# A change to a kernel

A Trainium2 kernel in raw Bass for eight cores. Each change is traced through the code before it is run; then its result is given, and at the end why.

## The inputs

From the reference program:

~~~python
kernel_name = 'mk_seq_postln_d1_jaxref_4096_18357c'
def setup_inputs(seed: int = 0):
    np.random.seed(seed)
    _w = jnp.asarray
    def _L0_attn_setup():
        import jax, jax.numpy as jnp
        import numpy as np
        NUM_HEADS = 32
        NUM_KV_HEADS = 8
        HEAD_DIM = 128
        HIDDEN = 4096
        BLOCK_SIZE = 16
        NUM_BLOCKS = 512
        BLOCKS_PER_REQ = 256
        B, S = (1, 2048)
        ROPE_BASE = 10000.0
        def _rope_cos_sin(seq_len, dim, dtype):
            inv_freq = 1.0 / ROPE_BASE ** (jnp.arange(0, dim, 2, dtype=jnp.float32) / dim)
            t = jnp.arange(seq_len, dtype=jnp.float32)
            freqs = jnp.outer(t, inv_freq)
            emb = jnp.concatenate([freqs, freqs], -1)
            return (jnp.cos(emb).astype(dtype), jnp.sin(emb).astype(dtype))
        def _rotate_half(x):
            d = x.shape[-1] // 2
            return jnp.concatenate([-x[..., d:], x[..., :d]], axis=-1)
        key = jax.random.key(seed)
        ks = jax.random.split(key, 6)
        sc = 0.02
        return {'hidden_states': jax.random.normal(ks[0], (B, S, HIDDEN), jnp.float32), 'k_cache': jax.random.normal(ks[1], (NUM_BLOCKS, NUM_KV_HEADS, BLOCK_SIZE, HEAD_DIM), jnp.float32), 'v_cache': jax.random.normal(ks[2], (NUM_BLOCKS, NUM_KV_HEADS, BLOCK_SIZE, HEAD_DIM), jnp.float32), 'Wq': jax.random.normal(ks[3], (HIDDEN, HIDDEN), jnp.float32) * sc, 'Wo': jax.random.normal(ks[4], (HIDDEN, HIDDEN), jnp.float32) * sc, 'block_table': jax.random.randint(ks[5], (BLOCKS_PER_REQ,), 0, NUM_BLOCKS, jnp.int32)}
    _L0_attn_in = _L0_attn_setup()
    def _L0_ffn_setup():
        import jax, jax.numpy as jnp
        import numpy as np
        UNITS = 4096
        INPUT_SIZE = 4096
        COMPRESSED = INPUT_SIZE * UNITS // 8
        key = jax.random.key(seed)
        k1, k2 = jax.random.split(key)
        x = jax.random.normal(k1, (2, 4096, INPUT_SIZE), dtype=jnp.float32)
        kernel = jax.random.randint(k2, (COMPRESSED,), -1, 2, dtype=jnp.int32).astype(jnp.int8)
        return {'x': x, 'kernel': kernel}
    _L0_ffn_in = _L0_ffn_setup()
    _d = {
        "L0_attn_hidden_states": _L0_attn_in["hidden_states"],
        "L0_attn_k_cache": _L0_attn_in["k_cache"],
        "L0_attn_v_cache": _L0_attn_in["v_cache"],
        "L0_attn_Wq": _L0_attn_in["Wq"],
        "L0_attn_Wo": _L0_attn_in["Wo"],
        "L0_attn_block_table": _L0_attn_in["block_table"],
        "L0_ffn_kernel": _L0_ffn_in["kernel"],
    }
    _x0 = _d["L0_attn_hidden_states"]
    _d["L0_attn_hidden_states"] = jax.random.normal(jax.random.fold_in(jax.random.key(seed), 1), (4, 4096, 4096), dtype=_x0.dtype)
    del _x0
    return _d
~~~

## The kernel

This version passes the check below. Lines that stand in the diff are not repeated here, as marked.

~~~python
import contextlib
import numpy as np
import ml_dtypes
import concourse.bass as bass
import concourse.mybir as mybir
from concourse.bass import IndirectOffsetOnAxis
from concourse.bass_utils import run_bass_kernel_spmd
F32 = mybir.dt.float32
BF16 = mybir.dt.bfloat16
I32 = mybir.dt.int32
I8 = mybir.dt.int8
AF = mybir.ActivationFunctionType
ALU = mybir.AluOpType
NCORES = 8
T = 2048
D = 4096
NH = 32
HD = 128
NKV = 8
NBLK, BS, NSEL = 512, 16, 256
HT = T // 2
NSTEP = 16
# ... lines 23 to 29 stand in the diff
EPS = 1e-5
SEQ = 4096
_NC_CACHE = None
def _host_tables(core):
    inv_freq = (np.float32(1.0) /
                np.power(np.float32(10000.0),
                         np.arange(0, HD, 2, dtype=np.float32) / np.float32(HD)))
    t = np.arange(SEQ, dtype=np.float32)
    freqs = np.outer(t, inv_freq).astype(np.float32)
    emb = np.concatenate([freqs, freqs], -1)
    cos = np.cos(emb).astype(np.float32)
    sin = np.sin(emb).astype(np.float32)
    off = (core % 2) * T
    cosT = np.ascontiguousarray(cos[off:off + T].T)
    sinT = np.ascontiguousarray(sin[off:off + T].T)
    sinT[64:] = -sinT[64:]
    return cosT.astype(ml_dtypes.bfloat16), sinT.astype(ml_dtypes.bfloat16)
def _staged_order():
    pro = ([("x", i) for i in range(4)] + [("wq", 0)] + [("x", i) for i in range(4, 8)]
           + [("wq", 1), ("k", 0), ("wq", 2)])
    heads = [[] for _ in range(64)]
    heads[0] = [("wq", 3), ("wq", 4)]
    heads[1] = [("k", 1), ("wq", 5)]
    heads[2] = [("wq", 6), ("wq", 7)]
    heads[3] = [("wq", 8), ("wq", 9)]
    for hd in range(4, 27):
        if hd % 4 == 1:
            heads[hd].append(("k", hd // 4 + 1))
            continue
        if hd % 4 == 2:
            heads[hd].append(("wq", hd + 5))
        if hd + 6 < 32:
            heads[hd].append(("wq", hd + 6))
    heads[28] = [("x", 8), ("x", 9)]
    heads[29] = [("x", 10), ("x", 11), ("x", 12)]
    heads[30] = [("x", 13), ("x", 14), ("x", 15), ("k", 8)]
    for hd in range(32, 64):
        heads[hd].append(("wo", hd - 32))
        if hd % 4 == 1 and hd // 4 + 1 < NSTEP:
            heads[hd].append(("k", hd // 4 + 1))
    return pro, heads
PRO, HEADS = _staged_order()
ITEM = {it: k for k, it in enumerate(PRO + [it for one in HEADS for it in one])}
STAGED = {}
_seen = [0, 0]
for _it, _k in ITEM.items():
    _seen[_k % 2] += 32 if _it[0] == "k" else 16
    STAGED[_it] = _seen[_k % 2]
def _moved(it):
    return 16 * (ITEM[it] // 2 + 1)
def _proj(u):
    if u >= 0 and u % NU == 1:
        u += 1
    if u < 992:
        return min(2048, 96 + 2 * (u + 1) + min(96, max(0, u - 31)))
    if u < 1024:
        return 2048 + 3 * (u - 991)
    return min(4096, 2144 + 2 * (u - 1023))
ROTATE = {}
for _u in range(UNITS):
    for _t in range(_proj(_u - 1) // 32, _proj(_u) // 32):
        ROTATE.setdefault(_u + 1, []).append(_t)
NV = 16
def _added(u):
    hd, j = divmod(u, NU)
    return NV * hd + max(1, j // 2)
def _sum_bank(hd, half):
# ... lines 97 to 116 stand in the diff
    def slot(it):
        return m.stg[ITEM[it] % 2]
    def transpose(it, out):
        e.wait_ge(m.d_stg[ITEM[it] % 2], STAGED[it])
        e.dma_start(out=out, in_=slot(it), transpose=True).then_inc(m.d_tr[ITEM[it] % 2], 16)
    def x_block(i):
        if i == 8:
            e.wait_ge(m.p_a, 64)
        o = (i % 8) * 128
        transpose(("x", i), m.xT.rearrange("p (c t) -> p c t", t=HT)[:, :, o:o + 128])
    def wq_block(n):
        if n >= 2:
            e.wait_ge(m.p_a, 2 * n - 2)
            e.wait_ge(m.d_wst[n % 2], 16 * min(n // 2, 16))
        if n < 32:
            transpose(("wq", n), m.wqT[n % 2].rearrange("p (c o) -> p c o", o=128))
        else:
            e.dma_start(out=m.wqT[n % 2], in_=m.wqTs[n - 32, :, :]).then_inc(m.d_wl[n % 2], 16)
    def wq_store(n):
        e.wait_ge(m.d_tr[ITEM["wq", n] % 2], _moved(("wq", n)))
        e.dma_start(out=m.wqTs[n, :, :], in_=m.wqT[n % 2]).then_inc(m.d_wst[n % 2], 16)
    def k_block(s):
        if s >= 2:
            e.wait_ge(m.p_s, 128 * (s - 1))
        transpose(("k", s), m.K[s % 2].rearrange("p (c q) -> p c q", q=128))
    def wo_block(i):
        if i:
            e.wait_ge(m.d_wos, 16 * i)
        transpose(("wo", i), m.wor.rearrange("p (c o) -> p c o", o=128))
    def wo_store(i):
        e.wait_ge(m.d_tr[ITEM["wo", i] % 2], _moved(("wo", i)))
        e.dma_start(out=m.woTs[i, :, :], in_=m.wor).then_inc(m.d_wos, 16)
    def cx_store(hd):
        s, h = divmod(hd, 4)
        head = (s % 8) * 4 + h
        t0 = (s // 8) * HT
        e.wait_ge(m.v_cx, hd + 1)
        e.dma_start(out=m.ctx_s[head, :, t0:t0 + HT], in_=m.ctxn[hd % 2]
                    ).then_inc(m.d_cx[hd % 2], 16)
    def tables(half):
        if half:
            e.wait_ge(m.v_ro, 64)
# ... lines 159 to 204 stand in the diff
    e.dma_start(out=m.konst[:, :], in_=m.konst_c).then_inc(m.d_const, 16)
    tables(0)
    for i in range(4):
        x_block(i)
    wq_block(0)
    for i in range(4, 8):
        x_block(i)
    wq_block(1)
    k_block(0)
    wq_store(0)
    wq_block(2)
    wq_store(1)
    wq_store(2)
    for hd in range(64):
        if hd < 28 and hd != 2:
            n = hd + 3 if hd == 0 else hd + 3 if hd == 1 else hd + 4
            wq_block(n)
            wq_store(n)
        if hd == 2:
            wq_block(5)
            wq_store(5)
        if hd in (28, 29):
            wq_block(hd + 4)
        if hd == 32:
            wq_block(34)
        if hd == 29:
            for i in range(8, 11):
                x_block(i)
            tables(1)
        if hd == 30:
            x_block(12)
            x_block(13)
        if hd:
            cx_store(hd - 1)
        if hd == 2:
            wq_block(6)
            wq_store(6)
        if hd == 29:
            x_block(11)
        if hd == 30:
            x_block(14)
            x_block(15)
        if 32 <= hd < 61:
            wq_block(hd + 3)
        if hd == 30:
            k_block(8)
        elif hd % 4 == 1 and hd // 4 + 1 < NSTEP and hd != 29:
            k_block(hd // 4 + 1)
        if hd >= 32:
            if hd > 32:
                wo_store(hd - 33)
            wo_block(hd - 32)
        if hd == 62:
            wo_load(0)
            wo_load(1)
# ... lines 260 to 291 stand in the diff
        kind, i = it
        if k >= 2:
            e.wait_ge(m.d_tr[k % 2], 16 * (k // 2))
        if kind != "k":
            src = {"x": m.x_in, "wq": m.wq_in, "wo": m.wo_in}[kind]
            e.dma_start(out=m.stg[k % 2], in_=src[i * 128:(i + 1) * 128, :]
                        ).then_inc(m.d_stg[k % 2], 16)
            return
        hk = i % NKV
        if i == 0:
            e.wait_ge(m.v_idx, 16)
        for b in range(2):
            e.indirect_dma_start(m.stg[k % 2][:, b * 2048:(b + 1) * 2048], None,
                                 m.kc_in.rearrange("b h r d -> (b h) (r d)"),
                                 IndirectOffsetOnAxis(m.idxh[:, b * 8 + hk:b * 8 + hk + 1], 0)
                                 ).then_inc(m.d_stg[k % 2], 16)
        if i >= 2:
            e.wait_ge(m.p_ctx, 128 * (i - 1))
        for b in range(2):
            e.indirect_dma_start(m.V[i % 2][:, b * 2048:(b + 1) * 2048], None,
# ... lines 312 to 326 stand in the diff
    sums_in = {6: 0, 7: 0}
    sums = 0
    def bank(b, n=512):
        return PA[:, b * 512:b * 512 + n]
    def project(k):
        a, c = divmod(k, 32)
        n, tt = divmod(a, 2)
        b = 6 + a % 2
        if c == 0:
            if tt == 0:
                if n < 32:
                    e.wait_ge(m.d_tr[ITEM["wq", n] % 2], _moved(("wq", n)))
                else:
                    e.wait_ge(m.d_wl[n % 2], 16 * ((n - 32) // 2 + 1))
            if n % 32 == 0:
                x0 = n // 4 + tt * 4
                for x in range(x0, x0 + 4):
                    e.wait_ge(m.d_tr[ITEM["x", x] % 2], _moved(("x", x)))
            if a >= 2:
                e.wait_ge(m.v_ro, a - 1)
            if sums_in[b]:
                e.wait_ge(m.a_sr, sums_in[b])
            in_bank[b] = a
        mm = e.matmul(bank(b), m.wqT[n % 2][:, c * 128:(c + 1) * 128],
                      m.xT[:, c * HT + tt * 512:c * HT + tt * 512 + 512],
                      start=(c == 0), stop=(c == 31))
        if c == 31:
            mm.then_inc(m.p_a, 1)
    def scores(u):
        s = u // 128
        hd, j = divmod(u, NU)
        if u % 128 == 0:
            e.wait_ge(m.d_tr[ITEM["k", s] % 2], _moved(("k", s)))
        if j == 0:
            e.wait_ge(m.v_q, 2 * hd + 2)
        if u >= 2:
            e.wait_ge(m.a_e, u - 1)
        kc = m.K[s % 2][:, j * 128:(j + 1) * 128]
        b = (u % 2) * 2
        q = m.qT[:, (hd % 4) * HT:(hd % 4 + 1) * HT]
        e.matmul(bank(b), kc, q[:, 0:512], start=True, stop=True)
        e.matmul(bank(b + 1), kc, q[:, 512:HT], start=True, stop=True
                 ).then_inc(m.p_s, 1)
    def context(u):
        s = u // 128
        hd, j = divmod(u, NU)
        if u % 128 == 0:
            e.wait_ge(m.d_v[s % 2], 32 * (s // 2 + 1))
        e.wait_ge(m.a_e, u + 1)
        if j == 0 and hd:
            e.wait_ge(m.a_cx, hd)
        vc = m.V[s % 2][:, j * 128:(j + 1) * 128]
        E = m.E[u % 14]
        e.matmul(bank(4), vc, E[:, 0:512], start=(j == 0), stop=(j == 31))
        e.matmul(bank(5), vc, E[:, 512:1024], start=(j == 0), stop=(j == 31)
                 ).then_inc(m.p_ctx, 1)
    def head_sums(hd, half):
        nonlocal sums
        b = _sum_bank(hd, half)
        e.wait_ge(m.v_acc, NV * (hd + 1))
        if in_bank[b] is not None:
            e.wait_ge(m.v_ro, in_bank[b] + 1)
        if sums_in[b]:
            e.wait_ge(m.a_sr, sums_in[b])
        sums += 1
        sums_in[b] = sums
# ... lines 393 to 429 stand in the diff
    e.wait_ge(m.d_const, 48)
    scores(0)
    for u in range(UNITS):
        hd, j = divmod(u, NU)
        if u + 1 < UNITS:
            scores(u + 1)
        if j == 0 and hd:
            context(u - 1)
        elif j == 2:
            context(u - 2)
            context(u - 1)
        elif j >= 3:
            context(u - 1)
        if hd and j in (9, 11):
            head_sums(hd - 1, j // 11)
        for k in range(_proj(u - 1), _proj(u)):
            project(k)
# ... lines 447 to 464 stand in the diff
        e.wait_ge(m.p_ctx, NU * (hd + 1))
        if hd:
            e.wait_ge(m.v_cx, hd)
        e.copy(m.cxf, PA[:, 2048:3072]).then_inc(m.a_cx, 1)
    def sums_row(hd, half):
        b = _sum_bank(hd, half)
        e.wait_ge(m.p_sum, 2 * hd + half + 1)
        if hd:
            e.wait_ge(m.v_cx, hd)
        e.copy(m.rcp[0:1, half * 512:(half + 1) * 512], PA[0:1, b * 512:b * 512 + 512]
               ).then_inc(m.a_sr, 1)
    def row_out(hd):
        e.wait_ge(m.a_sr, 2 * hd + 2)
        e.dma_start(out=m.sum_s[hd % 2:hd % 2 + 1, :], in_=m.rcp[0:1, :]).then_inc(m.d_r0, 16)
    def row_in(hd):
        e.wait_ge(m.d_r0, 16 * (hd + 1))
        e.dma_start(out=m.scol[:, :], in_=m.sum_s[hd % 2, :].rearrange("(p i) -> p i", i=8)
                    ).then_inc(m.d_r1, 16)
    def inverse_out(hd):
        e.wait_ge(m.v_rec, hd + 1)
        e.dma_start(out=m.inv_s[hd % 2, :].rearrange("(p i) -> p i", i=8), in_=m.rcol[:, :]
                    ).then_inc(m.d_r2, 16)
    def inverse_in(hd):
# ... lines 488 to 501 stand in the diff
        e.wait_ge(m.p_s, u + 1)
        if u >= 14:
            e.wait_ge(m.p_ctx, u - 13)
            e.wait_ge(m.v_acc, _added(u - 14))
        b = (u % 2) * 1024
        e.activation(m.E[u % 14], PA[:, b:b + 1024], AF.Exp, m.konst[:, 0:1], SCALE
                     ).then_inc(m.a_e, 1)
        if not hd:
            continue
        if j == 1:
            evacuate(hd - 1)
        if j in (10, 12):
            sums_row(hd - 1, j // 12)
        if j == 13:
            row_out(hd - 1)
        if j == 15:
            row_in(hd - 1)
        if j == 20:
            inverse_out(hd - 1)
        if j == 23:
            inverse_in(hd - 1)
    evacuate(63)
    sums_row(63, 0)
    sums_row(63, 1)
    row_out(63)
# ... lines 527 to 540 stand in the diff
    def rotate(a):
        b = 6 + a % 2
        t0 = (a % 2) * 512
        ps = PA[:, b * 512:b * 512 + 512]
        e.wait_ge(m.d_cs, 32 * (a // 64 + 1))
        e.wait_ge(m.p_a, a + 1)
        if a:
            e.wait_ge(m.v_q, a)
        e.tensor_mul(m.t1[0:64, :], ps[64:128, :], m.sin[64:128, t0:t0 + 512])
        e.tensor_mul(m.t1[64:128, :], ps[0:64, :], m.sin[0:64, t0:t0 + 512])
        e.tensor_mul(m.t2, ps, m.cos[:, t0:t0 + 512]).then_inc(m.v_ro, 1)
        n = a // 2
        o = (n % 4) * HT + t0
        if n >= 4 and t0 == 0:
            e.wait_ge(m.p_s, NU * (n - 3))
        e.wait_ge(m.v_ro, a + 1)
        e.tensor_add(m.qT[:, o:o + 512], m.t1, m.t2).then_inc(m.v_q, 1)
    def add_pair(hd, g):
        E = m.E2[(hd * 16 + g) % 7]
        e.wait_ge(m.a_e, hd * NU + 2 * g + 2)
        if g == 1:
            if hd:
                e.wait_ge(m.v_acc, NV * hd)
            e.tensor_add(m.acc2, m.E2[(hd * 16) % 7], E).then_inc(m.v_acc, 1)
        else:
            e.wait_ge(m.v_acc, NV * hd + g - 1)
            e.tensor_add(m.acc2, m.acc2, E).then_inc(m.v_acc, 1)
    def halves(hd):
        if hd:
            e.wait_ge(m.p_sum, 2 * hd)
        e.wait_ge(m.v_acc, NV * hd + NV - 1)
        e.tensor_add(m.acc, m.acc2[:, 0:1024], m.acc2[:, 1024:2048]).then_inc(m.v_acc, 1)
    def normalize(hd):
        e.wait_ge(m.a_cx, hd + 1)
        e.wait_ge(m.d_r3, 16 * (hd + 1))
        if hd >= 2:
            e.wait_ge(m.d_cx[hd % 2], 16 * (hd // 2))
        e.tensor_mul(m.ctxn[hd % 2], m.cxf, m.rcp).then_inc(m.v_cx, 1)
    def invert(hd):
        e.wait_ge(m.d_r1, 16 * (hd + 1))
        if hd:
            e.wait_ge(m.d_r2, 16 * hd)
        e.reciprocal(m.rcol[:, :], m.scol[:, :]).then_inc(m.v_rec, 1)
    def step():
# ... lines 585 to 634 stand in the diff
            e.tensor_scalar(m.idxh[:, b * 8 + hk:b * 8 + hk + 1], m.idx[:, b:b + 1], 8, hk,
                            op0=ALU.mult, op1=ALU.add).then_inc(m.v_idx, 1)
    for a in range(3):
        rotate(a)
    for u in range(UNITS):
        hd, j = divmod(u, NU)
        if j % 2 and j >= 3:
            add_pair(hd, j // 2)
        if j == 31:
# ... lines 644 to 688 stand in the diff
    def dram(name, shape, dtype, kind="Internal"):
        return nc.dram_tensor(name, shape, dtype, kind=kind).ap()
    m.x_in = dram("x_in", [T, D], F32, "ExternalInput")
    m.wq_in = dram("wq_in", [D, D], F32, "ExternalInput")
    m.wo_in = dram("wo_in", [D, D], F32, "ExternalInput")
    m.kc_in = dram("kc_in", [NBLK, NKV, BS, HD], F32, "ExternalInput")
    m.vc_in = dram("vc_in", [NBLK, NKV, BS, HD], F32, "ExternalInput")
    m.bt_in = dram("bt_in", [NSEL], I32, "ExternalInput")
    m.fk_in = dram("fk_in", [512, D], I8, "ExternalInput")
    m.cos_in = dram("cos_in", [HD, T], BF16, "ExternalInput")
    m.sin_in = dram("sin_in", [HD, T], BF16, "ExternalInput")
    m.y_out = dram("y_out", [T, D], F32, "ExternalOutput")
    m.wqTs = dram("wqT_s", [32, 128, 4096], BF16)
    m.woTs = dram("woT_s", [32, 128, 4096], BF16)
    m.ctx_s = dram("ctx_s", [NH, HD, T], BF16)
    m.sum_s = dram("sum_s", [2, HT], F32)
    m.inv_s = dram("inv_s", [2, HT], F32)
    m.ones_c = nc.inline_tensor(np.ones((128, 1), dtype=np.float32), name="ones_c").ap()
    m.konst_c = nc.inline_tensor(
        np.tile(np.array([[-CSHIFT, EPS, 0.0, 0.0]], dtype=np.float32), (128, 1)),
        name="konst_c").ap()
    base = (nc.sbuf_base + 63) // 64 * 64
    def at(name, off, cols, dtype):
        return nc.alloc_sbuf_tensor_at(name, [128, cols], dtype, offset=base + off)[:, :]
    m.xT = at("xT", 0, 32768, BF16)
    m.qT = at("qT", 65536, 4096, BF16)
    m.E2 = [at(f"E{k}", 73728 + 4096 * k if k < 6 else 176128, 2048, BF16) for k in range(7)]
    m.E = [m.E2[k // 2][:, k % 2 * 1024:(k % 2 + 1) * 1024] for k in range(14)]
    m.K = [at(f"K{k}", 98304 + 8192 * k, 4096, BF16) for k in range(2)]
    m.V = [at(f"V{k}", 114688 + 8192 * k, 4096, BF16) for k in range(2)]
    m.wqT = [at(f"wqT{k}", 131072 + 8192 * k, 4096, BF16) for k in range(2)]
    m.stg = [at(f"stg{k}", 147456 + 8192 * k, 4096, BF16) for k in range(2)]
    m.acc2 = at("acc2", 163840, 2048, F32)
    m.acc = at("acc", 172032, 1024, F32)
    m.rcp = at("rcp", 180224, 1024, F32)
    m.cxf = at("cxf", 184320, 1024, F32)
    m.ctxn = [at(f"ctxn{k}", 188416 + 2048 * k, 1024, BF16) for k in range(2)]
    m.t1 = at("ta", 192512, 512, F32)
    m.t2 = at("tb", 194560, 512, F32)
    m.cos = at("cos", 196608, 1024, BF16)
# ... lines 729 to 750 stand in the diff
        m.d_const, m.d_cs, m.d_wos, m.d_fk = s["d_const"], s["d_cs"], s["d_wos"], s["d_fk"]
        m.d_stg = [s["d_stg0"], s["d_stg1"]]
        m.d_tr = [s["d_tr0"], s["d_tr1"]]
        m.d_v = [s["d_v0"], s["d_v1"]]
        m.d_wst = [s["d_wst0"], s["d_wst1"]]
# ... lines 756 to 773 stand in the diff
                sync_program(e, m)
            @block.gpsimd
            def _(e):
                gpsimd_program(e, m)
            @block.tensor
            def _(e):
                tensor_program(e, m)
            @block.vector
            def _(e):
                vector_program(e, m)
            @block.scalar
            def _(e):
                scalar_program(e, m)
    return nc
def _get_nc():
    global _NC_CACHE
    if _NC_CACHE is None:
        _NC_CACHE = build_nc()
    return _NC_CACHE
def kernel(L0_attn_hidden_states, L0_attn_k_cache, L0_attn_v_cache,
           L0_attn_Wq, L0_attn_Wo, L0_attn_block_table, L0_ffn_kernel):
    x = np.ascontiguousarray(np.asarray(L0_attn_hidden_states, dtype=np.float32)
                             .reshape(16384, D))
    wq = np.ascontiguousarray(np.asarray(L0_attn_Wq, dtype=np.float32))
    wo = np.ascontiguousarray(np.asarray(L0_attn_Wo, dtype=np.float32))
    kc = np.ascontiguousarray(np.asarray(L0_attn_k_cache, dtype=np.float32))
    vc = np.ascontiguousarray(np.asarray(L0_attn_v_cache, dtype=np.float32))
    bt = np.ascontiguousarray(np.asarray(L0_attn_block_table, dtype=np.int32))
    fk = np.ascontiguousarray(np.asarray(L0_ffn_kernel, dtype=np.int8).reshape(512, D))
    nc = _get_nc()
    in_maps = []
    for c in range(NCORES):
        cosT, sinT = _host_tables(c)
        in_maps.append({
            "x_in": np.ascontiguousarray(x[c * T:(c + 1) * T]),
            "wq_in": wq, "wo_in": wo, "kc_in": kc, "vc_in": vc,
            "bt_in": bt, "fk_in": fk,
            "cos_in": cosT, "sin_in": sinT,
        })
    res = run_bass_kernel_spmd(nc, in_maps, core_ids=list(range(NCORES)))
    out = np.concatenate([np.asarray(r["y_out"]) for r in res.results], axis=0)
    return out.reshape(4, 4096, 4096)
if __name__ == "__main__":
    build_nc()
    print("build ok")
~~~

## The check

Each version is built for the chip and then run in the instruction-level simulator with its race detector on. The run must end, and the outputs must be finite and agree with the reference within bounds. A version can fail by a data race, a semaphore race, a deadlock, NaN or inf, wrong values, a read of memory that it has not written, or a refusal by the build. The simulator fills memory that was never written with NaN and refuses most reads of bytes that still belong to an earlier tile.

## Change 1, to the kernel above

~~~diff
--- before.py
+++ after.py
@@ -23,7 +23,6 @@
 NU = 32
 UNITS = NSTEP * 4 * NU
 NROW = T // 128
-NG = 4
 NOB = 16
 SCALE = float(np.float32(1.0) / np.float32(np.sqrt(np.float32(128.0))))
 CSHIFT = 10.0
@@ -97,20 +96,39 @@
     if hd == 63:
         return 7 - half
     return 7 - (_proj((hd + 1) * NU + (9, 11)[half] - 1) // 32) % 2
-def _std(row, second):
-    if row < 12:
-        return 2 * row + second + 1
-    return 24 + 4 * ((row - 12) // 2) + 2 * second + row % 2 + 1
+START = (0, 0, 2, 4, 16, 18, 22, 24, 32, 34, 38, 40, 48, 50, 54, 56)
+NPOS = START[-1] + NOB
+TILES = [(q, row) for q in range(NPOS) for row in range(NROW) if START[row] <= q < START[row] + NOB]
+LAST = [TILES.index((START[row] + NOB - 1, row)) for row in range(NROW)]
+PASSED = [0]
+for _q in range(NPOS):
+    PASSED.append(PASSED[-1] + sum(q == _q for q, _ in TILES))
+BEHIND = {"first": 0, "fold": 2, "ffn0": 6, "add0": 7, "ffn1": 8, "add1": 9, "second": 11}
+STAGES = {}
+FOLDED = []
+_at = -6
+for _row in range(NROW):
+    _at = max(LAST[_row], _at + 6)
+    FOLDED.append(_at + 5)
+    for _name, _d in BEHIND.items():
+        STAGES.setdefault(_at + _d, []).append((_name, _row))
+NTILE = max(STAGES) + 1
+MOMENTS = {}
+for _w in range(NTILE):
+    for _name, _row in STAGES.get(_w, ()):
+        if _name in ("first", "add1"):
+            MOMENTS[_name, _row] = len(MOMENTS) + 1
 class _Mem:
     pass
 SEMS = (
     "d_const", "d_stg0", "d_stg1", "d_tr0", "d_tr1", "d_v0", "d_v1", "d_cs",
     "d_wst0", "d_wst1", "d_wl0", "d_wl1", "d_wos", "d_wb0", "d_wb1", "d_cx0", "d_cx1",
-    "d_ct0", "d_ct1", "d_ct2", "d_ct3", "d_z0", "d_z1", "d_xs0", "d_xs1", "d_y0", "d_y1",
-    "d_fk", "d_r0", "d_r1", "d_r2", "d_r3",
+    "d_ct0", "d_ct1", "d_ct2", "d_ct3", "d_ct4", "d_z0", "d_z1", "d_z2", "d_z3", "d_z4", "d_z5",
+    "d_xs", "d_y0", "d_y1", "d_y2", "d_y3", "d_y4", "d_y5", "d_fk",
+    "d_r0", "d_r1", "d_r2", "d_r3",
     "p_a", "p_s", "p_ctx", "p_sum", "p_w", "p_f",
-    "a_e", "a_cx", "a_sr", "a_sq", "a_std",
-    "v_idx", "v_ro", "v_q", "v_acc", "v_rec", "v_cx", "v_w", "v_l", "v_p1", "v_fold", "v_f", "v_p4",
+    "a_e", "a_cx", "a_sr", "a_std",
+    "v_idx", "v_ro", "v_q", "v_acc", "v_rec", "v_cx", "v_w", "v_l", "v_mv", "v_fold", "v_f",
     "v_y",
 )
 def sync_program(e, m):
@@ -159,46 +177,33 @@
         t0 = half * HT
         e.dma_start(out=m.cos, in_=m.cos_in[:, t0:t0 + HT]).then_inc(m.d_cs, 16)
         e.dma_start(out=m.sin, in_=m.sin_in[:, t0:t0 + HT]).then_inc(m.d_cs, 16)
-    def wo_load(blk):
-        if blk < 2:
+    def wo_load(q):
+        if q < 2:
             e.wait_ge(m.p_a, 128)
         else:
-            e.wait_ge(m.p_w, 4 * (blk - 1))
-        if blk < NOB:
-            e.wait_ge(m.d_wos, 16 * (2 * blk + 2))
-        b = blk % NOB
+            e.wait_ge(m.p_w, PASSED[q - 1])
+        if q < NOB:
+            e.wait_ge(m.d_wos, 16 * (2 * q + 2))
+        b = q % NOB
         for h in range(2):
-            e.dma_start(out=m.woT[blk % 2][:, h * 4096:(h + 1) * 4096],
-                        in_=m.woTs[2 * b + h, :, :]).then_inc(m.d_wb[blk % 2], 16)
+            e.dma_start(out=m.woT[q % 2][:, h * 4096:(h + 1) * 4096],
+                        in_=m.woTs[2 * b + h, :, :]).then_inc(m.d_wb[q % 2], 16)
     def cx_load(row):
-        g, r = divmod(row, 4)
-        if g:
-            e.wait_ge(m.p_w, ((g - 1) * NOB + NOB - 1) * 4 + r + 1)
+        if row == 4:
+            e.wait_ge(m.p_s, UNITS)
+        elif row > 4:
+            e.wait_ge(m.p_w, LAST[row - 5] + 1)
         for k in range(2):
             e.wait_ge(m.d_cx[k], 16 * (16 if row < 8 else 32))
-        e.dma_start(out=m.ctxT[r].rearrange("p (h t) -> p h t", t=128),
+        e.dma_start(out=m.ctxT[row % 5].rearrange("p (h t) -> p h t", t=128),
                     in_=m.ctx_s[:, :, row * 128:(row + 1) * 128].rearrange("h d t -> d h t")
-                    ).then_inc(m.d_ct[r], 16)
-    def x_load(row):
-        if row < 2:
-            e.wait_ge(m.p_sum, 128)
-            e.wait_ge(m.v_cx, 64)
-            for k in range(2):
-                e.wait_ge(m.d_cx[k], 16 * 32)
-        else:
-            e.wait_ge(m.d_y[row % 2], 16 * (row // 2))
-        e.dma_start(out=m.z[row % 2], in_=m.x_in[row * 128:(row + 1) * 128, :]
-                    ).then_inc(m.d_z[row % 2], 16)
+                    ).then_inc(m.d_ct[row % 5], 16)
     def xs_transpose(row):
         e.wait_ge(m.v_fold, row + 1)
-        if row >= 2:
-            e.wait_ge(m.p_f, 2 * (row - 2) + 2)
-        e.dma_start(out=m.xsT[row % 2].rearrange("p (c t) -> p c t", t=128),
-                    in_=m.xsb[row % 2], transpose=True).then_inc(m.d_xs[row % 2], 16)
-    def y_store(row):
-        e.wait_ge(m.v_y, row + 1)
-        e.dma_start(out=m.y_out[row * 128:(row + 1) * 128, :], in_=m.z[row % 2]
-                    ).then_inc(m.d_y[row % 2], 16)
+        if row:
+            e.wait_ge(m.p_f, 2 * row)
+        e.dma_start(out=m.xsT.rearrange("p (c t) -> p c t", t=128), in_=m.xsb, transpose=True
+                    ).then_inc(m.d_xs, 16)
     e.dma_start(out=m.idx[:, :], in_=m.bt_in.rearrange("(b p) -> p b", p=128),
                 allow_slow_non_contiguous=True).then_inc(m.d_const, 16)
     e.dma_start(out=m.ones[:, :], in_=m.ones_c).then_inc(m.d_const, 16)
@@ -260,32 +265,20 @@
             for row in range(4):
                 cx_load(row)
     wo_store(31)
+    cx_load(4)
     cx_store(63)
-    for g in range(NG):
-        for b in range(NOB):
-            if g and b % 3 == 1 and b < 12:
-                xs_transpose((g - 1) * 4 + b // 3)
-            if g and b % 3 == 1 and 4 <= b <= 13:
-                y_store((g - 1) * 4 + b // 3 - 1)
-            if b == 14:
-                x_load(g * 4)
-            if g and b in (2, 5, 8):
-                x_load((g - 1) * 4 + b // 3 + 1)
-            if g * NOB + b + 2 < NG * NOB:
-                wo_load(g * NOB + b + 2)
-            if b == NOB - 1 and g + 1 < NG:
-                for r in range(4):
-                    cx_load((g + 1) * 4 + r)
-    for row in (12, 14):
-        if row == 14:
-            x_load(14)
-        x_load(row + 1)
+    done = 0
+    for q in range(NPOS):
+        while done < NROW and FOLDED[done] < PASSED[q + 1]:
+            xs_transpose(done)
+            done += 1
+        if q + 2 < NPOS:
+            wo_load(q + 2)
+        for row in range(NROW - 5):
+            if START[row] + NOB == q + 1:
+                cx_load(row + 5)
+    for row in range(done, NROW):
         xs_transpose(row)
-        xs_transpose(row + 1)
-        y_store(row)
-        y_store(row + 1)
-    e.wait_ge(m.d_y[0], 16 * 8)
-    e.wait_ge(m.d_y[1], 16 * 8)
 def gpsimd_program(e, m):
     def stage(it):
         k = ITEM[it]
@@ -312,15 +305,46 @@
                                  m.vc_in.rearrange("b h r d -> (b h) (r d)"),
                                  IndirectOffsetOnAxis(m.idxh[:, b * 8 + hk:b * 8 + hk + 1], 0)
                                  ).then_inc(m.d_v[i % 2], 16)
+    def x_load(row):
+        e.dma_start(out=m.z[row % 6], in_=m.x_in[row * 128:(row + 1) * 128, :]
+                    ).then_inc(m.d_z[row % 6], 16)
+    def fw_load(c):
+        e.dma_start(out=m.fw[c], in_=m.fk_in[c * 128:(c + 1) * 128, :]).then_inc(m.d_fk, 16)
+    def y_store(row):
+        e.wait_ge(m.v_y, row + 1)
+        e.dma_start(out=m.y_out[row * 128:(row + 1) * 128, :], in_=m.z[row % 6]
+                    ).then_inc(m.d_y[row % 6], 16)
     for it in PRO:
         stage(it)
     for one in HEADS:
         for it in one:
             stage(it)
+    e.wait_ge(m.p_a, 128)
+    x_load(0)
+    for k in range(2):
+        e.wait_ge(m.d_tr[k], 16 * ((len(ITEM) + 1 - k) // 2))
+    x_load(1)
     e.wait_ge(m.p_ctx, UNITS)
-    for c in range(4):
-        e.dma_start(out=m.fw[:, c * 4096:(c + 1) * 4096],
-                    in_=m.fk_in[c * 128:(c + 1) * 128, :]).then_inc(m.d_fk, 16)
+    e.wait_ge(m.v_acc, NV * 64)
+    x_load(2)
+    e.wait_ge(m.p_sum, 128)
+    x_load(3)
+    for c in range(3):
+        fw_load(c)
+    x_load(5)
+    e.wait_ge(m.d_wos, 16 * 32)
+    fw_load(3)
+    e.wait_ge(m.v_cx, 64)
+    for k in range(2):
+        e.wait_ge(m.d_cx[k], 16 * 32)
+    x_load(4)
+    for row in range(NROW):
+        y_store(row)
+        if row + 6 < NROW:
+            e.wait_ge(m.d_y[row % 6], 16 * (row // 6 + 1))
+            x_load(row + 6)
+    for k in range(6):
+        e.wait_ge(m.d_y[k], 16 * ((NROW + 5 - k) // 6))
 def tensor_program(e, m):
     PA = m.PA
     in_bank = {6: None, 7: None}
@@ -393,37 +417,35 @@
         o = half * 512
         e.matmul(bank(b)[0:1, :], m.ones[:, 0:1], m.acc[:, o:o + 512], start=True, stop=True
                  ).then_inc(m.p_sum, 1)
-    def out_tile(g, b, r):
-        w = (g * NOB + b) * 4 + r
-        blk = g * NOB + b
+    def out_tile(w):
+        q, row = TILES[w]
         if w == 0:
             e.wait_ge(m.a_e, UNITS)
-        if r == 0:
-            e.wait_ge(m.d_wb[blk % 2], 32 * (blk // 2 + 1))
-        if b == 0:
-            e.wait_ge(m.d_ct[r], 16 * (g + 1))
+        if w == PASSED[q]:
+            e.wait_ge(m.d_wb[q % 2], 32 * (q // 2 + 1))
+        if q == START[row]:
+            e.wait_ge(m.d_ct[row % 5], 16 * (row // 5 + 1))
         if w >= 4:
             e.wait_ge(m.v_w, w - 3)
-        wo = m.woT[blk % 2].rearrange("p (h c o) -> p c h o", h=2, o=128)
+        wo = m.woT[q % 2].rearrange("p (h c o) -> p c h o", h=2, o=128)
         for c in range(NH):
-            mm = e.matmul(bank(w % 4, 256), m.ctxT[r][:, c * 128:(c + 1) * 128], wo[:, c, :, :],
-                          start=(c == 0), stop=(c == NH - 1))
+            mm = e.matmul(bank(w % 4, 256), m.ctxT[row % 5][:, c * 128:(c + 1) * 128],
+                          wo[:, c, :, :], start=(c == 0), stop=(c == NH - 1))
         mm.then_inc(m.p_w, 1)
     def ffn(row, half):
         if half == 0:
-            e.wait_ge(m.d_xs[row % 2], 16 * (row // 2 + 1))
+            e.wait_ge(m.d_xs, 16 * (row + 1))
             if row == 0:
                 e.wait_ge(m.d_fk, 64)
                 e.wait_ge(m.a_cx, 64)
                 e.wait_ge(m.a_sr, 128)
         if row or half:
             e.wait_ge(m.v_f, 2 * row + half)
-        xs = m.xsT[row % 2]
         for ic in range(4):
             for nn in range(4):
-                o = ic * 4096 + half * 2048 + nn * 512
-                mm = e.matmul(bank(4 + nn), xs[:, ic * 128:(ic + 1) * 128], m.fw[:, o:o + 512],
-                              start=(ic == 0), stop=(ic == 3))
+                o = half * 2048 + nn * 512
+                mm = e.matmul(bank(4 + nn), m.xsT[:, ic * 128:(ic + 1) * 128],
+                              m.fw[ic][:, o:o + 512], start=(ic == 0), stop=(ic == 3))
         mm.then_inc(m.p_f, 1)
     for k in range(_proj(-1)):
         project(k)
@@ -447,18 +469,14 @@
     context(UNITS - 1)
     head_sums(63, 0)
     head_sums(63, 1)
-    for g in range(NG):
-        for b in range(NOB):
-            for r in range(4):
-                out_tile(g, b, r)
-                if g and b % 3 == 2 and b <= 11 and r == 1:
-                    ffn((g - 1) * 4 + b // 3, 0)
-                if g and b % 3 == 0 and 3 <= b <= 12 and r == 0:
-                    ffn((g - 1) * 4 + b // 3 - 1, 1)
-    for row in (12, 14):
-        for k in range(2):
-            ffn(row + k, 0)
-            ffn(row + k, 1)
+    for w in range(NTILE):
+        if w < len(TILES):
+            out_tile(w)
+        for name, row in STAGES.get(w, ()):
+            if name == "ffn0":
+                ffn(row, 0)
+            elif name == "ffn1":
+                ffn(row, 1)
 def scalar_program(e, m):
     PA = m.PA
     def evacuate(hd):
@@ -488,14 +506,10 @@
         e.wait_ge(m.d_r2, 16 * (hd + 1))
         e.dma_start(out=m.rcp, in_=m.inv_s[hd % 2, :].partition_broadcast(128)
                     ).then_inc(m.d_r3, 16)
-    def deviation(row, second):
-        st = m.stat[row % 2]
-        e.wait_ge(m.v_p4 if second else m.v_p1, row + 1)
-        e.activation(m.attnb[row % 8], m.z[row % 2], AF.Square, st[:, 2:3], 1.0,
-                     accum_out=st[:, 3:4]).then_inc(m.a_sq, 1)
-        e.wait_ge(m.a_sq, _std(row, second))
-        e.activation(st[:, 4:5], st[:, 3:4], AF.Sqrt, m.konst[:, 1:2], 1.0 / D
-                     ).then_inc(m.a_std, 1)
+    def deviation(k, row):
+        mv = m.mv[row % 2]
+        e.wait_ge(m.v_mv, k)
+        e.activation(mv[:, 2:3], mv[:, 1:2], AF.Sqrt, m.konst[:, 1:2], 1.0).then_inc(m.a_std, 1)
     e.wait_ge(m.d_const, 48)
     for u in range(UNITS):
         hd, j = divmod(u, NU)
@@ -527,14 +541,8 @@
     row_in(63)
     inverse_out(63)
     inverse_in(63)
-    for row in range(12):
-        deviation(row, 0)
-        deviation(row, 1)
-    for row in (12, 14):
-        deviation(row, 0)
-        deviation(row + 1, 0)
-        deviation(row, 1)
-        deviation(row + 1, 1)
+    for (_, row), k in MOMENTS.items():
+        deviation(k, row)
 def vector_program(e, m):
     PA = m.PA
     steps = 0
@@ -585,50 +593,46 @@
         nonlocal steps
         steps += 1
         return steps
-    def out_tile(g, b, r):
-        w = (g * NOB + b) * 4 + r
-        row = g * 4 + r
+    def out_tile(w):
+        q, row = TILES[w]
+        z = m.z[row % 6][:, q % NOB * 256:(q % NOB + 1) * 256]
         e.wait_ge(m.p_w, w + 1)
-        if b == 0 and row >= 8:
-            e.wait_ge(m.a_std, _std(row - 8, 1))
-        e.tensor_copy(m.attnb[row % 8][:, b * 256:(b + 1) * 256],
-                      PA[:, (w % 4) * 512:(w % 4) * 512 + 256]).then_inc(m.v_w, 1)
-    def add_rows(row):
-        st, z = m.stat[row % 2], m.z[row % 2]
-        e.wait_ge(m.d_z[row % 2], 16 * (row // 2 + 1))
-        e.wait_ge(m.v_w, ((row // 4) * NOB + NOB - 1) * 4 + row % 4 + 1)
-        e.scalar_tensor_tensor(z, z, 1.0, m.attnb[row % 8], ALU.mult, ALU.add,
-                               accum_out=st[:, 0:1]).then_inc(m.v_l, 1)
+        if q == START[row]:
+            e.wait_ge(m.d_z[row % 6], 16 * (row // 6 + 1))
+        e.tensor_add(z, PA[:, (w % 4) * 512:(w % 4) * 512 + 256], z).then_inc(m.v_w, 1)
+    def moments(row, c0, c1):
+        z, bn = m.z[row % 6], m.bn[row % 2]
+        for c in range(c0, c1):
+            e.bn_stats(bn[:, 6 * c:6 * c + 6], z[:, c * 512:(c + 1) * 512]).then_inc(m.v_l, 1)
+            step()
+    def together(row):
+        e.wait_ge(m.v_l, steps)
+        e.bn_aggr(m.mv[row % 2][:, 0:2], m.bn[row % 2][:, :]).then_inc(m.v_mv, 1)
+    def scale_row(row, name, sem):
+        mv, z = m.mv[row % 2], m.z[row % 6]
+        e.wait_ge(m.a_std, MOMENTS[name, row])
+        e.reciprocal(mv[:, 3:4], mv[:, 2:3]).then_inc(m.v_l, 1)
         e.wait_ge(m.v_l, step())
-        e.tensor_scalar_mul(st[:, 2:3], st[:, 0:1], -1.0 / D).then_inc(m.v_p1, 1)
-    def scale_rows(row, second, sem):
-        st, z = m.stat[row % 2], m.z[row % 2]
-        e.wait_ge(m.a_std, _std(row, second))
-        e.reciprocal(st[:, 5:6], st[:, 4:5]).then_inc(m.v_l, 1)
-        e.wait_ge(m.v_l, step())
-        e.tensor_scalar(z, z, st[:, 2:3], st[:, 5:6], op0=ALU.add, op1=ALU.mult
+        e.tensor_scalar(z, z, mv[:, 0:1], mv[:, 3:4], op0=ALU.subtract, op1=ALU.mult
                         ).then_inc(sem, 1)
     def fold(row):
-        z = m.z[row % 2]
-        scale_rows(row, 0, m.v_l)
+        z = m.z[row % 6]
+        scale_row(row, "first", m.v_l)
         e.wait_ge(m.v_l, step())
-        e.tensor_add(m.f1, z[:, 0:2048], z[:, 2048:4096]).then_inc(m.v_l, 1)
+        e.tensor_add(m.f1, z[:, 0:1024], z[:, 1024:2048]).then_inc(m.v_l, 1)
+        for o in (2048, 3072):
+            e.wait_ge(m.v_l, step())
+            e.tensor_add(m.f1, m.f1, z[:, o:o + 1024]).then_inc(m.v_l, 1)
         e.wait_ge(m.v_l, step())
-        e.tensor_add(m.f1[:, 0:1024], m.f1[:, 0:1024], m.f1[:, 1024:2048]).then_inc(m.v_l, 1)
-        e.wait_ge(m.v_l, step())
-        if row >= 2:
-            e.wait_ge(m.d_xs[row % 2], 16 * (row // 2))
-        e.tensor_add(m.xsb[row % 2], m.f1[:, 0:512], m.f1[:, 512:1024]).then_inc(m.v_fold, 1)
+        if row:
+            e.wait_ge(m.d_xs, 16 * row)
+        e.tensor_add(m.xsb, m.f1[:, 0:512], m.f1[:, 512:1024]).then_inc(m.v_fold, 1)
     def add_ffn(row, half):
-        st, z = m.stat[row % 2], m.z[row % 2]
-        zh = z[:, half * 2048:(half + 1) * 2048]
+        zh = m.z[row % 6][:, half * 2048:(half + 1) * 2048]
         e.wait_ge(m.p_f, 2 * row + half + 1)
-        e.scalar_tensor_tensor(zh, zh, 1.0, PA[:, 2048:4096], ALU.mult, ALU.add,
-                               accum_out=st[:, half:half + 1]).then_inc(m.v_f, 1)
-        if half:
-            e.wait_ge(m.v_f, 2 * row + 2)
-            e.tensor_scalar(st[:, 2:3], st[:, 0:1], st[:, 1:2], -1.0 / D, op0=ALU.add,
-                            op1=ALU.mult).then_inc(m.v_p4, 1)
+        e.tensor_add(zh, PA[:, 2048:4096], zh).then_inc(m.v_f, 1)
+        e.wait_ge(m.v_f, 2 * row + half + 1)
+        moments(row, 4 * half, 4 * half + 4)
     e.wait_ge(m.d_const, 48)
     for b in range(2):
         for hk in range(NKV):
@@ -644,45 +648,29 @@
             halves(hd)
         for a in ROTATE.get(u, ()):
             rotate(a)
-        if hd and j == 17:
+        if hd and j == 13:
             invert(hd - 1)
         if hd and j == 25:
             normalize(hd - 1)
     invert(63)
     normalize(63)
-    for g in range(NG):
-        for b in range(NOB):
-            for r in range(4):
-                if g == 0 and b == 0 and r == 0:
-                    e.wait_ge(m.v_acc, NV * 64)
-                if g == 1 and b == 0 and r == 0:
-                    for k in range(2):
-                        e.wait_ge(m.d_tr[k], 16 * ((len(ITEM) + 1 - k) // 2))
-                out_tile(g, b, r)
-                if not g:
-                    continue
-                row = (g - 1) * 4 + b // 3
-                if b % 3 == 1 and r == 0 and 4 <= b <= 13:
-                    scale_rows(row - 1, 1, m.v_y)
-                if b % 3 == 0 and r == 1 and 3 <= b <= 12:
-                    add_ffn(row - 1, 1)
-                if b % 3 == 0 and r == 1 and b <= 9:
-                    add_rows(row)
-                if b % 3 == 1 and r == 0 and b <= 10:
-                    fold(row)
-                if b % 3 == 2 and r == 2 and b <= 11:
-                    add_ffn(row, 0)
-    for row in (12, 14):
-        add_rows(row)
-        add_rows(row + 1)
-        fold(row)
-        fold(row + 1)
-        add_ffn(row, 0)
-        add_ffn(row, 1)
-        add_ffn(row + 1, 0)
-        add_ffn(row + 1, 1)
-        scale_rows(row, 1, m.v_y)
-        scale_rows(row + 1, 1, m.v_y)
+    for w in range(NTILE):
+        if w < len(TILES):
+            out_tile(w)
+        for name, row in STAGES.get(w, ()):
+            if name == "first":
+                e.wait_ge(m.v_w, LAST[row] + 1)
+                moments(row, 0, 8)
+                together(row)
+            elif name == "fold":
+                fold(row)
+            elif name == "add0":
+                add_ffn(row, 0)
+            elif name == "add1":
+                add_ffn(row, 1)
+                together(row)
+            elif name == "second":
+                scale_row(row, "add1", m.v_y)
 def build_nc():
     nc = bass.Bass("TRN2", target_bir_lowering=False)
     m = _Mem()
@@ -729,22 +717,23 @@
     m.sin = at("sin", 198656, 1024, BF16)
     m.wor = at("wor", 200704, 4096, BF16)
     m.woT = [at(f"woT{k}", 16384 * k, 8192, BF16) for k in range(2)]
-    m.ctxT = [at(f"ctxT{k}", 32768 + 8192 * k, 4096, BF16) for k in range(4)]
-    m.fw = at("fw", 98304, 16384, BF16)
-    m.attnb = [at(f"attnb{k}", (65536 if k < 4 else 98304) + 8192 * k, 4096, BF16)
-               for k in range(8)]
-    m.z = [at(f"z{k}", 163840 + 16384 * k, 4096, F32) for k in range(2)]
-    m.f1 = at("fold", 196608, 2048, F32)
-    m.xsb = [at(f"xsb{k}", 204800 + 1024 * k, 512, BF16) for k in range(2)]
-    m.xsT = [at(f"xsT{k}", 206848 + 1024 * k, 512, BF16) for k in range(2)]
-    m.idx = nc.alloc_sbuf_tensor_at("idx", [128, 2], I32, offset=base + 208896)
-    m.idxh = nc.alloc_sbuf_tensor_at("idxh", [128, 16], I32, offset=base + 208960)
-    m.ones = nc.alloc_sbuf_tensor_at("ones", [128, 1], F32, offset=base + 209024)
-    m.konst = nc.alloc_sbuf_tensor_at("konst", [128, 4], F32, offset=base + 209088)
-    m.scol = nc.alloc_sbuf_tensor_at("scol", [128, 8], F32, offset=base + 209152)
-    m.rcol = nc.alloc_sbuf_tensor_at("rcol", [128, 8], F32, offset=base + 209184)
-    m.stat = [nc.alloc_sbuf_tensor_at(f"stat{k}", [128, 8], F32, offset=base + 209216 + 32 * k)
-              for k in range(2)]
+    m.ctxT = [at(f"ctxT{k}", 32768 + 8192 * k, 4096, BF16) for k in range(5)]
+    m.z = [at(f"z{k}", o, 4096, F32)
+           for k, o in enumerate((131072, 147456, 73728, 163840, 180224, 90112))]
+    m.fw = [at(f"fw{k}", o, 4096, BF16) for k, o in enumerate((106496, 114688, 122880, 196608))]
+    m.f1 = at("fold", 204800, 1024, F32)
+    m.xsb = at("xsb", 208896, 512, BF16)
+    m.xsT = at("xsT", 209920, 512, BF16)
+    m.idx = nc.alloc_sbuf_tensor_at("idx", [128, 2], I32, offset=base + 210944)
+    m.idxh = nc.alloc_sbuf_tensor_at("idxh", [128, 16], I32, offset=base + 211008)
+    m.ones = nc.alloc_sbuf_tensor_at("ones", [128, 1], F32, offset=base + 211072)
+    m.konst = nc.alloc_sbuf_tensor_at("konst", [128, 4], F32, offset=base + 211136)
+    m.scol = nc.alloc_sbuf_tensor_at("scol", [128, 8], F32, offset=base + 211200)
+    m.rcol = nc.alloc_sbuf_tensor_at("rcol", [128, 8], F32, offset=base + 211232)
+    m.mv = [nc.alloc_sbuf_tensor_at(f"mv{k}", [128, 8], F32, offset=base + 211264 + 32 * k)
+            for k in range(2)]
+    m.bn = [nc.alloc_sbuf_tensor_at(f"bn{k}", [128, 48], F32, offset=base + 211328 + 192 * k)
+            for k in range(2)]
     m.PA = nc.alloc_psum_tensor("PA", [128, 4096], F32)
     with contextlib.ExitStack() as es:
         s = {name: es.enter_context(nc.semaphore(name)) for name in SEMS}
@@ -756,18 +745,17 @@
         m.d_wl = [s["d_wl0"], s["d_wl1"]]
         m.d_wb = [s["d_wb0"], s["d_wb1"]]
         m.d_cx = [s["d_cx0"], s["d_cx1"]]
-        m.d_ct = [s["d_ct0"], s["d_ct1"], s["d_ct2"], s["d_ct3"]]
-        m.d_z = [s["d_z0"], s["d_z1"]]
-        m.d_xs = [s["d_xs0"], s["d_xs1"]]
-        m.d_y = [s["d_y0"], s["d_y1"]]
+        m.d_ct = [s["d_ct0"], s["d_ct1"], s["d_ct2"], s["d_ct3"], s["d_ct4"]]
+        m.d_z = [s["d_z0"], s["d_z1"], s["d_z2"], s["d_z3"], s["d_z4"], s["d_z5"]]
+        m.d_y = [s["d_y0"], s["d_y1"], s["d_y2"], s["d_y3"], s["d_y4"], s["d_y5"]]
+        m.d_xs = s["d_xs"]
+        m.d_r0, m.d_r1, m.d_r2, m.d_r3 = s["d_r0"], s["d_r1"], s["d_r2"], s["d_r3"]
         m.p_a, m.p_s, m.p_ctx = s["p_a"], s["p_s"], s["p_ctx"]
         m.p_sum, m.p_w, m.p_f = s["p_sum"], s["p_w"], s["p_f"]
-        m.a_e, m.a_cx, m.a_sq, m.a_std = s["a_e"], s["a_cx"], s["a_sq"], s["a_std"]
-        m.v_idx, m.v_ro, m.v_acc = s["v_idx"], s["v_ro"], s["v_acc"]
-        m.v_rec, m.v_w, m.v_l, m.v_p1 = s["v_rec"], s["v_w"], s["v_l"], s["v_p1"]
-        m.v_fold, m.v_f, m.v_p4, m.v_y = s["v_fold"], s["v_f"], s["v_p4"], s["v_y"]
-        m.v_q, m.v_cx, m.a_sr = s["v_q"], s["v_cx"], s["a_sr"]
-        m.d_r0, m.d_r1, m.d_r2, m.d_r3 = s["d_r0"], s["d_r1"], s["d_r2"], s["d_r3"]
+        m.a_e, m.a_cx, m.a_sr, m.a_std = s["a_e"], s["a_cx"], s["a_sr"], s["a_std"]
+        m.v_idx, m.v_ro, m.v_q, m.v_acc = s["v_idx"], s["v_ro"], s["v_q"], s["v_acc"]
+        m.v_rec, m.v_cx, m.v_w, m.v_l = s["v_rec"], s["v_cx"], s["v_w"], s["v_l"]
+        m.v_mv, m.v_fold, m.v_f, m.v_y = s["v_mv"], s["v_fold"], s["v_f"], s["v_y"]
         with nc.Block() as block:
             @block.sync
             def _(e):
~~~

### Trace

Step 1. The diff, in its order.
- Constants: `NG` goes. `_std` becomes `START`, `TILES`, `LAST`, `PASSED`, `STAGES`, `FOLDED`, `MOMENTS`.
- SEMS: five `d_ct`, six `d_z`, six `d_y`, one `d_xs`, new `v_mv`. `a_sq`, `v_p1`, `v_p4` go.
- Sync: `wo_load` waits by `PASSED`; `cx_load` uses 5 slots; one `xsT`; x loads and y stores leave.
- GpSimd: x loads, four `fw` pieces, y stores.
- TensorE: `out_tile(w)` on banks 0-3, `ffn` on 4-7.
- ScalarE: `deviation` is one Sqrt.
- VectorE: adds into `z`, `bn_stats`/`bn_aggr`, new fold, `invert` at j=13.
- Memory map: `ctxT` x5, `z` x6, `fw` x4, `f1`, `xsb`, `xsT`, `mv`, `bn`.

Step 2. Tables by hand. Tiles per q: 2 for q 0-1, 3 for 2-3, 4 for 4-15, 3 for 16-19, 2 for 20-21, 3 for 22-23, 4 for 24-63, 3 for 64-65, 2 for 66-69, 1 for 70-71. The sum is 256 = 16x16. `PASSED[16]`=58, `PASSED[22]`=74, `PASSED[24]`=80. `_at` for rows 0-15: 54, 60, 66, 72, 108, 116, 132, 140, 172, 180, 196, 204, 236, 243, 252, 258. NTILE is 270. Each row sees 16 consecutive q, so `q % NOB` names each 256-column block once.

Step 3. Does each first load into `z` and `fw` come after the old readers?
- z0 (131072) lies on wqT: `e.wait_ge(m.p_a, 128)` covers all projections, and TensorE waited on the last `d_wl`, whose loads had waited on `d_wst`.
- z1 lies on stg: 96 items, so each `d_tr` wait is 16*48, the full count.
- z2 (73728-90112) lies on E0-E3: `p_ctx` UNITS and `v_acc` 1024 cover both readers.
- z3 lies on acc2, acc, E6: `p_sum` 128 adds the reader of acc.
- fw0-2 lie on K1, V0, V1, and z5 on E4, E5, K0: `p_ctx` UNITS covers V. The last context waited on `a_e`, which followed `p_s`, so K is free.
- fw3 (196608-204800) lies on cos, sin and half of wor: `d_wos` 512 ends the wor reads. The last scores waited on `v_q` 128, which followed `v_ro`, so the tables are free.
- z4 (180224-196608) lies on rcp, cxf, ctxn, ta, tb: `v_cx` 64 and both `d_cx` at 512; the row DMAs on rcp precede `d_r3`, which normalize awaited.
All of these are ordered.

Step 4. Other moved buffers. `ctxT[4]` (65536) lies on qT: `e.wait_ge(m.p_s, UNITS)`. `f1` (204800) lies on the other half of wor: fold(0) runs at w=56, in q=15, whose `wo_load(15)` waited for `d_wos` 16*32; VectorE inherits that through `p_w`. `xsb` and `xsT` (208896-210944) are fresh bytes, since idx moved to 210944.

Step 5. Space: the last bytes are 211328+384 = 211712. The SBUF page of the Trainium skill gives about 208 KiB usable, 212992. That leaves 1280 bytes for `nc.sbuf_base` and rounding. The base is not printed, so a small risk stays open.

Step 6. Can z reuse deadlock? Row r+6 needs `v_y` r+1, then store and load. Row 6 starts at tile 76; second(0) is at 65. Row 7: 83 against 71. Row 8: 115 against 77. Row 10: 139 against 119. Row 12: 179 against 143. Row 15: 211 against 191. Each VectorE write of y precedes the wait. Final `d_y` waits: k=0 gives 21//6=3 (rows 0, 6, 12), k=4 gives 17//6=2 (rows 4, 10). They agree.

Step 7. Can Sync and TensorE block each other? `xs_transpose(0)` has FOLDED 59, below PASSED[17]=61, so it goes out at q=16, before wo_load(18). Block 16 is already loaded, so tile 56 and fold(0) are reachable; ffn0 comes at 60. In general FOLDED is at least PASSED[q] at the issuing q, so the ffn0 needing that transpose lies after every tile Sync awaited earlier. `p_f` 2*row needs ffn1(row-1), which is at most `_at+2` of this row. Rows 14 and 15 (FOLDED 257, 263) are issued after the loop. cx_load(5) goes at q=15, row 5 starts at 18; cx_load(14) at 49, starts 54. No cycle.

Step 8. cx_load(4) stands before cx_store(63). It needs only `p_s` UNITS and 256 on each `d_cx`, neither of which depends on store 63. Row 8, which needs 512, is issued at q=19, after it.

Step 9. `invert` at j=13 against `row_in` at ScalarE's j=15: does VectorE starve ScalarE? Exp of j=15 needs `v_acc` of `_added(32hd+1)`=16hd+1, met at j=3, and `p_s` from TensorE's iteration 14 start. Projections up to iteration 13 need rotations two groups back, already run; head_sums at 9 and 11 need `v_acc` from the former head and rotations already past. ScalarE's sums rows at j=10 and 12 free the banks. VectorE stalls but the chain ends.

Step 10. PSUM. Tile w waits `v_w` w-3 for its bank; w=0 waits `a_e` UNITS. ffn(0,0) waits `a_cx` 64 and `a_sr` 128 for banks 4-7, later halves wait `v_f`. VectorE takes one PSUM input and one SBUF input in each `tensor_add` that reads PSUM, which the PSUM page allows. `start` is on the first matmul of each group and no two open groups share a bank.

Step 11. `v_l` counting. Fold: reciprocal, tensor_scalar and three adds increment, and five `step()` calls follow. moments: one step per increment. second: one and one. So every wait names the current total. Enumeration of `MOMENTS` follows the same list order VectorE runs, and ScalarE replays it, so `v_mv` k and `a_std` k match.

Step 12. Small-tile reuse with two slots. second(row) at `_at+11` reads mv; first(row+2) comes at `_at+12` or later and its bn_aggr waits for `v_l` of bn_stats queued after that read. The vector queue is strict FIFO per the skill's PSUM page, but does a later increment cover an earlier instruction? `rotate` rests on it: t1's writes carry no increment and the add waits for them only on `v_ro`. bn is rewritten for row+2 only after `v_mv` led to `a_std`, which second awaited. f1 is reused after `p_f` followed `v_fold`. xsb is rewritten after `d_xs` 16*row; xsT after `p_f` 2*row.

Step 13. Arithmetic. fold sums four 1024 blocks and then two 512 halves: the same eight chunks as before. bn_stats writes 6 columns per 512 elements, 48 in all, fully written before each bn_aggr. The code takes column 0 as mean and 1 as variance; Sqrt adds EPS from konst column 1, then subtract mean and multiply by the reciprocal. The attention result no longer rounds to bf16. The Trainium skill does not give bn_stats' layout; the flat [128, 48] operand is a small open point. The int8 to bf16 fw cast stays on GpSimd, where casts are allowed.

Step 14. No fault was found. The riskiest new access is the load of z4 over rcp, cxf, ctxn and the rotate temporaries, closed by `e.wait_ge(m.v_cx, 64)` with `e.wait_ge(m.d_cx[k], 16 * 32)`. What remains is the unprinted SBUF base and the bn operand form. The forecast is a pass.

Verdict before the run: it passes the check (chance of passing: 85 in 100).

### Result

The version passed the check. It also gave the right result on a Trainium2 chip.

## Why change 1 passed

A near version deadlocked:

~~~text
DeadlockException: Deadlock detected!
simulate(): machine quiescent with 5 timeline(s) still parked — deadlock:
  Core 0: PE waits for SP, SP waits for PE.
  Core 0: PE is stuck at I-22855 (EventSemaphore, just before kernel.py:444): d_xs (Sem128) is 64 and must be >= 80. SP I-932 (DmaTransposeAnt, kernel.py:203) would add 16, but comes 5 instructions after I-927, where SP is stuck; 11 more instructions would add to it.
  Core 0: SP is stuck at I-927 (EventSemaphore, just before kernel.py:187): p_w (Sem144) is 115 and must be >= 116. PE I-22906 (Matmult, kernel.py:429) would add 1, but comes 51 instructions after I-22855, where PE is stuck; 140 more instructions would add to it.
[cut]
~~~

From that version to this one:

~~~diff
--- before.py
+++ after.py
@@ -106,7 +106,9 @@
 BEHIND = {"first": 0, "fold": 2, "ffn0": 6, "add0": 7, "ffn1": 8, "add1": 9, "second": 11}
 STAGES = {}
-_at = 0
+FOLDED = []
+_at = -6
 for _row in range(NROW):
-    _at = max(LAST[_row], _at + 6) if _row else LAST[0]
+    _at = max(LAST[_row], _at + 6)
+    FOLDED.append(_at + 5)
     for _name, _d in BEHIND.items():
         STAGES.setdefault(_at + _d, []).append((_name, _row))
@@ -266,15 +268,16 @@
     cx_load(4)
     cx_store(63)
+    done = 0
     for q in range(NPOS):
+        while done < NROW and FOLDED[done] < PASSED[q + 1]:
+            xs_transpose(done)
+            done += 1
         if q + 2 < NPOS:
             wo_load(q + 2)
-        for row in range(NROW):
-            if START[row] + NOB == q + 1 and row + 5 < NROW:
+        for row in range(NROW - 5):
+            if START[row] + NOB == q + 1:
                 cx_load(row + 5)
-            if START[row] + NOB == q:
-                xs_transpose(row)
-    for row in (14, 15):
-        if START[row] + NOB >= NPOS:
-            xs_transpose(row)
+    for row in range(done, NROW):
+        xs_transpose(row)
 def gpsimd_program(e, m):
     def stage(it):
~~~

The risky place is the Sync queue in the output phase. One in-order stream issues both `wo_load`, which waits for output tiles, and `xs_transpose`, which `ffn` needs while TensorE is still making tiles.

In the near version `xs_transpose(row)` stood at `START[row] + NOB == q`, after `wo_load(q + 2)`. For row 4 that is q=32, where `wo_load(34)` waits for `PASSED[33]` = 116. `LAST[4]` is 108, so "ffn0" of row 4 runs after tile 114, with `p_w` at 115. It waits for `d_xs` 16*5 = 80. The message shows exactly this: `d_xs` 64 against 80, `p_w` 115 against 116.

The passing version issues by `FOLDED[done] < PASSED[q + 1]`, before the `wo_load` of that turn. Row 4 has `FOLDED` 113. At q=31 the limit is 112, so it goes out at q=32, ahead of `wo_load(34)`; the largest tile count awaited before it is `PASSED[32]` = 112.

In general a row not issued one q earlier has `FOLDED` at least `PASSED[q]`, while the latest `wo_load` issued has waited for only `PASSED[q]`. Its "ffn0" runs one tile after `FOLDED`, so TensorE can always meet that count. The rule, that a queue's earlier waits must be satisfiable without its later instructions, follows from the code and the message.

The trace in hindsight. The forecast was right. Step 7 decided it: it found the Sync and TensorE loop as the danger and closed it with `FOLDED` against `PASSED`, the very lines that differ in the near version. Its worked row was 0, where the near order also gets through (`wo_load(18)` needs 61, and "ffn0" runs after tile 60); the general sentence covers row 4. Step 5 rested on the unprinted `nc.sbuf_base`, step 13 on the bn operand form and on the column order of `bn_aggr`, and step 12 on reading a later VectorE increment as covering earlier work. The accepted build settles the space and the operand form, and the right values settle the column order for these inputs.

To carry over. When one in-order DMA queue feeds two stages of a software pipeline, compare, for each row, the tile count its earlier loads wait for with the tile at which the consumer blocks on the later transfer; test every row, not only the first.
